# A change to a kernel

A Trainium2 kernel in raw Bass. Each change is traced through the code before it is run; then its result is given, and at the end why.

## The inputs

The reference program's inputs, by name, type and shape:

~~~text
x: float32 [4, 512, 256]
ctx_2048: float32 [4, 1024, 512]
mask_S_fk1: float32 [512]
mask_S_fk0: float32 [512]
L0_xattn_Wq: float32 [256, 1024]
L0_xattn_Wk: float32 [512, 1024]
L0_xattn_Wv: float32 [512, 1024]
L0_xattn_Wo: float32 [1024, 256]
L0_xattn_bo: float32 [256]
L0_xattn_token_indices_A: int32 [2]
L0_xattn_token_indices_B: int32 [2]
L1_xattn_wq: float32 [256, 256]
L1_xattn_wk: float32 [512, 64]
L1_xattn_wv: float32 [512, 64]
L1_xattn_wo: float32 [256, 256]
L1_xattn_norm_w: float32 [256]
L2_xattn_Wq: float32 [256, 1024]
L2_xattn_Wk: float32 [512, 1024]
L2_xattn_Wv: float32 [512, 1024]
L2_xattn_Wo: float32 [1024, 256]
L2_xattn_bo: float32 [256]
L2_xattn_token_indices_A: int32 [2]
L2_xattn_token_indices_B: int32 [2]
L3_xattn_Wq: float32 [256, 1024]
L3_xattn_Wk: float32 [512, 1024]
L3_xattn_Wv: float32 [512, 1024]
L3_xattn_Wo: float32 [1024, 256]
L3_xattn_bo: float32 [256]
L3_xattn_token_indices_A: int32 [2]
L3_xattn_token_indices_B: int32 [2]
~~~

## The kernel

This version passes the check below. Parts that the changes do not touch are left out, as marked.

~~~python
from contextlib import ExitStack
import concourse.bass as bass
from concourse import mybir
ALU = mybir.AluOpType
ACT = mybir.ActivationFunctionType
F32 = mybir.dt.float32
F16 = mybir.dt.float16
I32 = mybir.dt.int32
AX_X = mybir.AxisListType.X
P = 128
B, TQ, C = 4, 512, 256
TK, CT = 1024, 512
CQ, CK, KT, QT = C // P, CT // P, TK // P, TQ // P
LAYERS, PAIRS, HD, GD = 4, 8, 64, 16
STARTS = (0, PAIRS * B, (PAIRS + 4) * B, (2 * PAIRS + 4) * B)
N = (3 * PAIRS + 4) * B
GROUPED = 1
G0, G1 = STARTS[1], STARTS[2]
GH = 4
GV = 32
WIDE = (0, 2, 3)
HALF = 512
RING = 6
# ... lines 24 to 35 left out
FLAG_LO, FLAG_M, FLAG_GQ, FLAG_GK, FLAG_EPS, FLAG_GM, FLAG_G1 = range(7)
# ... lines 37 to 39 left out
def grouped(p):
    return G0 <= p < G1
def set_of(p):
    return p // B
# ... lines 44 to 57 left out
def has_values(p):
    return not G0 + B <= p < G1
def loads_before(w):
    return 3 * w - min(max(w - G0 // B, 0), (G1 - G0) // B)
def owner(n):
    p = max(q for q in range(n // KT + 1) if units(q) <= n)
    return p, n - units(p)
def first_of_wide(p):
    return p in (STARTS[i] for i in WIDE)
# ... lines 67 to 72 stand in the diff
def added(kt):
    return max(kt, 1)
def bank_users():
    users = []
    def then(kind, p, bank=None):
        users.append((kind, p, (1 - users[-1][2] if users else 0) if bank is None else bank))
    for s in range(-2, N + 1):
        now, nxt, far, past = 0 <= s < N, 0 <= s + 1 < N, 0 <= s + 2 < N, 0 <= s - 1 < N
        if not grouped(s):
            if rms_batch(s) is not None:
                then("ms", rms_batch(s))
            if past:
                if not grouped(s - 1):
                    then("pvb", s - 1)
                then("sum", s - 1)
            if far:
                then("k0", s + 2)
            if nxt and has_values(s + 1):
# ... lines 91 to 99 stand in the diff
                then("pva", s)
            if past:
# ... lines 102 to 135 stand in the diff
    if value > 0:
        eng.wait_ge(sem, value)
def build(nc, a, out):
    with ExitStack() as ctx:
        def sb(name, shape, dt):
            return ctx.enter_context(nc.sbuf_tensor(name, shape, dt))
        def sem(name):
            return ctx.enter_context(nc.semaphore(name))
        x32 = sb("x32", [P, CQ, B * TQ], F32)
# ... lines 145 to 159 left out
        ext_k = sb("ext_k", [P, 2, TK], F16)
# ... lines 161 to 173 left out
        sq = sb("sq", [P, CQ, TQ], F32)
        v_rms = sb("v_rms", [P, TQ], F32)
        y_rms = sb("y_rms", [P, TQ], F32)
        iota = sb("iota_sb", [P, TK], F16)
# ... lines 178 to 199 left out
        own_t = sq[:].rearrange("p c t -> p (c t)").bitcast(F16)[:, 0:TK]
        other_t = sq[:].rearrange("p c t -> p (c t)").bitcast(F16)[:, TK:2 * TK]
        ps_st = ctx.enter_context(nc.psum_tensor("ps_st", [P, 2, 2, TQ], F32))
        ps_sm = ctx.enter_context(nc.psum_tensor("ps_sm", [P, 2, HALF], F32))
# ... lines 204 to 216 left out
        s_ext_k = sem("s_ext_k")
# ... lines 218 to 220 left out
        s_xs = sem("s_xs")
# ... lines 222 to 248 left out
        s_x = sem("s_x")
        s_bias = sem("s_bias")
        s_bias_sb = sem("s_bias_sb")
        s_sq = sem("s_sq")
# ... lines 253 to 258 left out
        s_pv = sem("s_pv")
        s_g_o = sem("s_g_o")
        s_ones = sem("s_ones")
# ... lines 262 to 267 stand in the diff
        def bank(kind, p):
            return ps_j[:, place[kind, p], :]
        def values_of(p):
            b = batch_of(p)
            if grouped(p) and b >= 2:
# ... lines 273 to 279 stand in the diff
            return t[:, :, b * TQ:(b + 1) * TQ]
        block = ctx.enter_context(nc.Block())
        @block.sync
        def _(sp):
# ... lines 284 to 306 left out
            def load_group_values():
                sp.wait_ge(s_max, units(G0))
# ... lines 309 to 339 left out
        def _(pool):
            G = nc.gpsimd
            chain = [0]
            def link(ins):
                chain[0] += 1
                ins.then_inc(s_pool, 1)
                pool.wait_ge(s_pool, chain[0])
            def split_x(layer, b):
# ... lines 348 to 360 left out
                last = G.tensor_tensor(of_batch(xl, b), src, of_batch(xh, b), ALU.subtract)
                if layer != GROUPED:
                    link(last)
                    w = WIDE.index(layer)
                    for c in range(CQ):
                        xb = x32[:, c, b * TQ:(b + 1) * TQ]
                        last = G.tensor_scalar(xb, xb, bo[:, w * CQ + c:w * CQ + c + 1], None, ALU.add)
                last.then_inc(s_xs, 1)
            def add(p, kt):
                n = units(p) + kt
                total = acc[:, p % 2, :]
                pool.wait_ge(s_exp, n + 1)
                if kt == 1:
                    reaches(pool, s_sum, p - 1)
                    if G1 <= p < G1 + 2:
                        pool.wait_ge(s_pv, KT * (groups(p) + p - G1 - 1))
                    first = pt[:, (n - 1) % RING, :]
                else:
                    pool.wait_ge(s_acc, ADDS * wides(p) + kt - 1)
                    first = total
                G.tensor_tensor(total, first, pt[:, n % RING, :], ALU.add).then_inc(s_acc, 1)
# ... lines 382 to 385 left out
            def normalize(p):
# ... lines 387 to 392 left out
                G.tensor_tensor(o, o, rinv[:], ALU.mult).then_inc(s_o, 1)
            def output_lo(p):
                pool.wait_ge(s_o_h, p + 1)
                reaches(pool, s_out, 2 * p)
                G.tensor_tensor(o_l[:], o_un[:, p % 2, :], o_h[:], ALU.subtract).then_inc(s_o_l, 1)
            for s in range(-2, N + 1):
                now, far, past = 0 <= s < N, 0 <= s + 2 < N, 0 <= s - 1
                summing = now and not grouped(s)
                if far and layer_of(s + 2) != GROUPED and s + 2 - STARTS[layer_of(s + 2)] < B:
# ... lines 402 to 409 stand in the diff
                    add(s, 2)
# ... lines 411 to 417 stand in the diff
                    column_of_ones(s + 1, 1)
        @block.tensor
        def _(pe):
            MM = nc.tensor.matmul
            filled = [0]
            def take(kind, p):
# ... lines 424 to 427 left out
                if earlier:
# ... lines 429 to 443 left out
                    elif before in ("out0", "out1"):
                        pe.wait_ge(s_x, 2 * m + 1 + int(before[3]))
# ... lines 446 to 461 left out
            def project_k(p, half, part=None):
                b, r, w = batch_of(p), set_of(p) % 2, GK0 if grouped(p) else WK0
                keys = slice(half * HALF, (half + 1) * HALF)
                if part != 1:
                    pe.wait_ge(s_w_l, set_of(p) + 1)
# ... lines 467 to 475 left out
            def project_q(p, tile):
                b, r, n = batch_of(p), set_of(p) % 2, 2 * P if grouped(p) else P
                pe.wait_ge(s_xs, B * layer_of(p) + b + 1)
                dst = take(f"q{tile}", p)
                cols = [slice(WQ0 + c * n + tile * P, WQ0 + c * n + (tile + 1) * P) for c in range(CQ)]
                products(dst, [(w_h[:, r, cols[c]], w_l[:, r, cols[c]], of_batch(xh, b)[:, c], of_batch(xl, b)[:, c])
                               for c in range(CQ)]).then_inc(s_q, 1)
            def project_v(p, half):
# ... lines 484 to 490 left out
                for k in range(4):
                    kt = slice((half * 4 + k) * P, (half * 4 + k + 1) * P)
                    last = products(dst[:, k * P:(k + 1) * P],
                                    [(ctx_h[:, b, c, kt], ctx_l[:, b, c, kt], wh[:, c * P:(c + 1) * P],
                                      wl[:, c * P:(c + 1) * P]) for c in range(CK)])
                last.then_inc(s_v, 1)
            def project_out(p, c):
                pe.wait_ge(s_o_l, p + 1)
                pe.wait_ge(s_wo_l, set_of(p) + 1)
                dst = take(f"out{c}", p)
                cc = slice(c * P, (c + 1) * P)
                products(dst, [(wo_h[:, cc], wo_l[:, cc], o_h[:], o_l[:])]).then_inc(s_out, 1)
            def maxima(p, u):
# ... lines 504 to 506 left out
                    pe.wait_ge(s_k_l, 2 * p + 1 + half)
                    pe.wait_ge(s_q_l, queries(p) + 1 + tile)
                else:
# ... lines 510 to 520 stand in the diff
                dst = maxima_in(p, u)
                for h in range(2):
                    d = slice(h * HD, (h + 1) * HD)
                    last = MM(dst[:, h, :], queries_in(p, tile)[d, t * P:(t + 1) * P],
                              k_h[d, r, half * HALF:(half + 1) * HALF], start=True, stop=True)
                last.then_inc(s_max_mm, 1)
            def rows_of_maxima(p, tile):
                pe.wait_ge(s_nm16, p + 1)
                dst = take(f"nm{tile}", p)
                for t in range(QT):
                    cols = nmg_w[:, t, 2 * tile:2 * tile + 2, :] if grouped(p) else nm_w[:, t]
                    last = MM(dst[:, t * P:(t + 1) * P], cols.rearrange("p h n -> p (h n)"), ident[:], start=True,
                              stop=True)
                last.then_inc(s_nm, 1)
            def scores(p, i):
# ... lines 536 to 542 left out
                for side in range(2):
                    kt = 2 * i + side
# ... lines 545 to 550 left out
                pe.wait_ge(s_ext_k, 1 + WIDE.index(layer))
                buf = 1 if layer == 2 else 0
                for j in range(4):
                    kt, rows = 2 * i + j % 2, slice(32 * j, 32 * j + 32)
                    last = MM(ps_st[:, j % 2, j // 2, :], ext_k[rows, buf, kt * P:(kt + 1) * P], ext_q[rows, p % 2, :],
                              start=False, stop=True)
                    if j >= 2:
                        last.then_inc(s_st, 1)
            def group_scores(p, j):
                kt, tile, r = j // 2, j % 2, p % 3
# ... lines 561 to 566 left out
                for h in range(2):
                    d = slice(h * HD, (h + 1) * HD)
                    last = MM(ps_sm[:, h, :], k_h[d, r, kt * P:(kt + 1) * P], queries_in(p, tile)[d, :], start=True,
                              stop=True)
                last.then_inc(s_st, 1)
            def group_attend(p, kt):
# ... lines 573 to 577 left out
                for h in range(GH):
                    rows = slice(h * GV, (h + 1) * GV)
                    last = MM(bank("pv", p)[rows, :], values_of(p)[:, kt, g * GV:(g + 1) * GV],
                              pt[:, (units(p) + 2 * kt + h // 2) % RING, h % 2 * TQ:(h % 2 + 1) * TQ],
                              start=kt == 0, stop=kt == KT - 1)
                last.then_inc(s_pv, 1)
            def attend(p, part):
                pe.wait_ge(s_exp, units(p) + 4 * part + 4)
                pe.wait_ge(s_v_sb, values_before(p) + 1 + part)
                dst = take("pvb" if part else "pva", p)
                for k in range(4):
                    kt = part * 4 + k
                    for h in range(2):
                        last = MM(dst[h * HD:(h + 1) * HD, :], values_of(p)[:, kt, h * HD:(h + 1) * HD],
                                  pt[:, (units(p) + kt) % RING, h * TQ:(h + 1) * TQ], start=k == 0, stop=k == 3)
                last.then_inc(s_pvb if part else s_pva, 1)
            def sums(p):
                if grouped(p):
                    pe.wait_ge(s_g_o, groups(p) + 1)
                    MM(take("sum", p), sel[:], o_un[:, p % 2, :], start=True, stop=True).then_inc(s_sum, 1)
                    return
                pe.wait_ge(s_acc, ADDS * (wides(p) + 1))
                dst = take("sum", p)
                for h in range(2):
                    last = MM(dst[h * HD:(h + 1) * HD, :], ones[:], acc[:, p % 2, h * TQ:(h + 1) * TQ], start=True,
                              stop=True)
                last.then_inc(s_sum, 1)
            def mean_squares(b):
                pe.wait_ge(s_sq, b + 1)
                dst = take("ms", b)
                for c in range(CQ):
                    last = MM(dst, mean[:], sq[:, c, :], start=c == 0, stop=c == CQ - 1)
                last.then_inc(s_ms, 1)
            def bias_matrix(n):
                w, t, half = n // 8, n % 8 // 2, n % 2
                pe.wait_ge(s_ext_k, w + 1)
                buf = 1 if WIDE[w] == 2 else 0
                MM(take("bias", n), bias_q[0:32, t * P:(t + 1) * P], ext_k[0:32, buf, half * HALF:(half + 1) * HALF],
                   start=True, stop=True).then_inc(s_bias, 1)
            pe.wait_ge(s_const, 16 * (N_CONST - 1))
            pe.wait_ge(s_init, 1)
# ... lines 619 to 626 stand in the diff
                    peak()
# ... lines 628 to 725 stand in the diff
                else:
                    wide_slot(s)
        @block.scalar
        def _(act):
            A = nc.scalar.activation
            chain = [0]
            def link(ins):
                chain[0] += 1
                ins.then_inc(s_act, 1)
                act.wait_ge(s_act, chain[0])
            def context_hi(n):
                act.wait_ge(s_ctx_in[STAGE_OF[n]], 16 * (1 + STAGE_OF[:n].count(STAGE_OF[n])))
                keys = slice(n % 2 * HALF, (n % 2 + 1) * HALF)
                A(ctx_h[:, n // 2, :, keys], stage[STAGE_OF[n]], ACT.Copy).then_inc(s_ctx_h, 1)
            def weights_hi(w):
# ... lines 741 to 746 left out
                if layer_of_set(w) == GROUPED:
# ... lines 748 to 751 left out
                    A(w_h[:, r, cc], w_raw[:, cc], ACT.Copy, scale=WS).then_inc(s_w_h, 1)
                else:
                    A(w_h[:, r], w_raw[:], ACT.Copy, scale=WS).then_inc(s_w_h, 1)
            def group_values_hi():
                act.wait_ge(s_wv_in, 16)
                A(wv_h, wv_raw, ACT.Copy, scale=WS).then_inc(s_wv_h, 1)
            def wo_hi(w):
                act.wait_ge(s_wo_in, 16 * (w + 1))
                reaches(act, s_out, 2 * B * w)
                A(wo_h[:], wo_raw[:], ACT.Copy, scale=WS).then_inc(s_wo_h, 1)
            def keys_hi(p, half):
                r, keys = p % 3, slice(half * HALF, (half + 1) * HALF)
                act.wait_ge(s_k, 2 * p + 1 + half)
                reaches(act, s_st, units(p - 2))
                if grouped(p):
                    A(k_l[:, r, keys], bank(f"k{half}", p), ACT.Identity, bias=flags[:, FLAG_G1:FLAG_G1 + 1],
                      scale=flags[:, FLAG_GK:FLAG_GK + 1]).then_inc(s_k_h, 1)
                else:
                    A(k_h[:, r, keys], bank(f"k{half}", p), ACT.Copy, scale=1 / WS).then_inc(s_k_h, 1)
            def queries_hi(p, tile=0):
                act.wait_ge(s_q, queries(p) + 1 + tile)
                if grouped(p):
                    act.wait_ge(s_q_l, queries(p) + tile)
                    A(q_part[:], bank(f"q{tile}", p), ACT.Copy, scale=flags[:, FLAG_GQ:FLAG_GQ + 1]).then_inc(s_q_h, 1)
                else:
                    reaches(act, s_st, units(p - 2))
                    A(q_h[:, p % 3, :], bank("q0", p), ACT.Copy, scale=QS).then_inc(s_q_h, 1)
            def values(p, half):
# ... lines 780 to 784 left out
                elif G1 <= p < G1 + 2:
                    act.wait_ge(s_pv, KT * (groups(p - B) + 1))
# ... lines 787 to 790 left out
            def exponentials(p, j):
                n = units(p) + j
                act.wait_ge(s_st, n + 1)
                if n >= RING:
                    q, k = owner(n - RING)
                    if grouped(q):
                        act.wait_ge(s_pv, KT * groups(q) + k // 2 + 1)
# ... lines 798 to 803 left out
                A(pt[:, n % RING, :], src.rearrange("p h q -> p (h q)"), ACT.Exp).then_inc(s_exp, 1)
            def sums_out(p):
                act.wait_ge(s_sum, p + 1)
                reaches(act, s_o, p)
                A(rinv[:], bank("sum", p), ACT.Copy).then_inc(s_sum_sb, 1)
            def first_half_out(p):
                act.wait_ge(s_pva, wides(p) + 1)
                reaches(act, s_o_l, p - 1)
                A(o_un[:, p % 2, :], bank("pva", p), ACT.Copy).then_inc(s_pva_sb, 1)
            def group_out(p):
                act.wait_ge(s_pv, KT * (groups(p) + 1))
                reaches(act, s_o_l, p - 1)
                A(o_un[:, p % 2, :], bank("pv", p), ACT.Copy).then_inc(s_g_o, 1)
            def columns_of_maxima(p):
                reaches(act, s_nm, queries(p))
                if grouped(p):
                    act.wait_ge(s_comb, groups(p) + 1)
                    act.wait_ge(s_st, units(G0))
                    A(nmg_w.rearrange("p t h n -> p (t h) n"),
                      nmg_min.unsqueeze(2).broadcast_to([P, QT * GH, HD]), ACT.Copy).then_inc(s_nm16, 1)
                else:
                    act.wait_ge(s_max, units(p) + KT)
                    A(nm_w[:].rearrange("p t h n -> p (t h) n"),
                      nmx[:, 1].rearrange("p t h -> p (t h)").unsqueeze(2).broadcast_to([P, 2 * QT, HD]), ACT.Copy
                      ).then_inc(s_nm16, 1)
            def output_hi(p):
# ... lines 830 to 835 stand in the diff
                A(v_rms[:], bank("ms", b), ACT.Identity, bias=flags[:, FLAG_EPS:FLAG_EPS + 1]).then_inc(s_ms_sb, 1)
                act.wait_ge(s_ms_sb, b + 1)
                link(A(y_rms[:], v_rms[:], ACT.Ln))
                A(y_rms[:], y_rms[:], ACT.Exp, scale=-0.5).then_inc(s_rsqrt, 1)
            def bias_out(n):
                w, t, half = n // 8, n % 8 // 2, n % 2
                act.wait_ge(s_bias, n + 1)
                reaches(act, s_max, units(STARTS[WIDE[w]]) if WIDE[w] != 2 else 0)
                if WIDE[w] == 2:
                    act.wait_ge(s_v, values_before(G0 + B))
                A(bias_m[:, t, half * HALF:(half + 1) * HALF], bank("bias", n), ACT.Copy).then_inc(s_bias_sb, 1)
# ... lines 847 to 852 left out
            def wide_slot(s):
                now, nxt, far, past = 0 <= s < N, 0 <= s + 1 < N, 0 <= s + 2 < N, 0 <= s - 1 < N
                if s == -1:
# ... lines 856 to 863 stand in the diff
                    exponentials(s, 1)
                if rms_batch(s) is not None:
                    root_mean_squares(rms_batch(s))
                if s == G0 - 1:
                    group_values_hi()
                if past:
                    sums_out(s - 1)
                if far:
                    keys_hi(s + 2, 0)
                if now:
                    exponentials(s, 2)
                    exponentials(s, 3)
                if nxt and has_values(s + 1):
                    values(s + 1, 0)
                if past:
# ... lines 879 to 887 stand in the diff
                    if s % B == 0 and set_of(s) + 1 < N // B:
                        weights_hi(set_of(s) + 1)
                    first_half_out(s)
                    exponentials(s, 6)
                    exponentials(s, 7)
                if nxt and not grouped(s + 1):
# ... lines 894 to 909 stand in the diff
                    if i == 12:
                        queries_hi(s + 2)
                    if i == 14 and grouped(s + 2):
# ... lines 913 to 940 stand in the diff
                else:
                    wide_slot(s)
        @block.vector
        def _(dve):
            V = nc.vector
            chain = [0]
            def link(ins):
                chain[0] += 1
                ins.then_inc(s_dve, 1)
                dve.wait_ge(s_dve, chain[0])
            def split_lo(dst, src, scale, hi):
                return V.scalar_tensor_tensor(dst, src, scale, hi, ALU.mult, ALU.subtract)
            def flag(i):
                return flags[:, i:i + 1]
# ... lines 955 to 971 left out
                dve.wait_ge(s_wv_h, 1)
                split_lo(wv_l, wv_raw, WS, wv_h).then_inc(s_wv_l, 1)
# ... lines 974 to 996 stand in the diff
                to, hi = (k_h, k_l) if grouped(p) else (k_l, k_h)
                split_lo(to[:, r, keys], bank(f"k{half}", p), 1 / WS, hi[:, r, keys]).then_inc(s_k_l, 1)
            def queries_lo(p, tile=0):
                dve.wait_ge(s_q_h, queries(p) + 1 + tile)
                if grouped(p):
                    dve.wait_ge(s_st, units(p - 2))
                    split_lo(queries_in(p, tile), bank(f"q{tile}", p), GQS, q_part[:]).then_inc(s_q_l, 1)
                else:
                    split_lo(q_l[:, p % 3, :], bank("q0", p), QS, q_h[:, p % 3, :]).then_inc(s_q_l, 1)
            def maxima(p, u):
# ... lines 1007 to 1021 left out
                for h in range(2):
                    last = V.tensor_tensor_reduce(
# ... lines 1024 to 1026 left out
                last.then_inc(s_max, 1)
            def both_halves(p):
                dve.wait_ge(s_max, units(p + 1))
                dve.wait_ge(s_nm16, p)
                V.tensor_reduce(nmg_min, nmg[:].rearrange("p a t h -> p (t h) a"), AX_X, ALU.min
                                ).then_inc(s_comb, 1)
            def group_rows(p, tile):
                dve.wait_ge(s_nm, queries(p) + 1 + tile)
                q = queries_in(p, tile)
                V.scalar_tensor_tensor(q, bank(f"nm{tile}", p), flag(FLAG_GM), q, ALU.mult, ALU.add).then_inc(s_tile, 1)
# ... lines 1037 to 1041 left out
            def second_half(p):
                dve.wait_ge(s_pvb, wides(p) + 1)
                dve.wait_ge(s_pva_sb, wides(p) + 1)
                o = o_un[:, p % 2, :]
                V.tensor_tensor(o, bank("pvb", p), o, ALU.add).then_inc(s_o_un, 1)
            def reciprocal(p, part):
                dve.wait_ge(s_sum_sb, p + 1)
                r = rinv[:, part * 256:(part + 1) * 256]
                V.reciprocal(r, r).then_inc(s_rinv, 1)
            def add_out(p, c):
                dve.wait_ge(s_out, 2 * p + c + 1)
# ... lines 1053 to 1063 stand in the diff
                link(V.tensor_tensor(t_rms, y_rms[:], y_rms[:], ALU.mult))
                link(V.tensor_tensor(t_rms, t_rms, v_rms[:], ALU.mult))
                link(V.tensor_scalar(t_rms, t_rms, -0.5, 1.5, ALU.mult, ALU.add))
                link(V.tensor_tensor(y_rms[:], t_rms, y_rms[:], ALU.mult))
                for c in range(CQ):
                    last = V.tensor_tensor(sq[:, c, :], of_batch(x32, b)[:, c], y_rms[:], ALU.mult)
                last.then_inc(s_xn, 1)
# ... lines 1071 to 1076 left out
            link(V.tensor_tensor(tok_f[:], tok_f[:], tok_w, ALU.add))
            link(V.tensor_scalar(mask_t, mask_t, -1.0, 1.0, ALU.mult, ALU.add))
            link(V.tensor_scalar(mask_t, mask_t, -SUPPRESS, None, ALU.mult))
            link(V.tensor_copy(bias_q[:], mask_t))
            link(V.tensor_scalar(sq[:, 1, :], bias_q[:], flag(FLAG_LO), None, ALU.mult))
            V.tensor_tensor(bias_q[:], mask_t, sq[:, 1, :], ALU.subtract).then_inc(s_init, 1)
            context_lo(0)
# ... lines 1084 to 1097 stand in the diff
                    for n in range(4, 8):
                        context_lo(n)
                peak()
# ... lines 1101 to 1189 stand in the diff
                else:
                    wide_slot(s)
def constants(np):
# ... lines 1193 to 1195 left out
    flags[:, FLAG_M] = rows % 32 == 4
# ... lines 1197 to 1202 left out
    iota = np.tile(np.arange(TK, dtype=np.float16), (P, 1))
# ... lines 1204 to 1244 left out
~~~

## The check

Each version is built for the chip and then run in the instruction-level simulator with its race detector on. The run must end, and the outputs must be finite and agree with the reference within bounds. A version can fail by a data race, a semaphore race, a deadlock, NaN or inf, wrong values, a read of memory that it has not written, or a refusal by the build. The simulator fills memory that was never written with NaN and refuses most reads of bytes that still belong to an earlier tile. The race detector takes semaphore waits and drains, with what follows from them, as order. Queue order serves between TensorE's matmuls and transposes, except in the row-tile case below; on another engine it does not order a compute instruction's write after an earlier compute instruction's read, whatever the distance. It also counts as data races, when nothing orders them, two engines on one PSUM bank and 32-partition quadrant, reads included; two matmuls from different row tiles of one tiling mode into one bank and quadrant; and two Pool instructions in which different Q7 cores both read or both write the same 16 partitions, the cores being counted from each operand's start partition. A wait on an engine's compute instruction covers its earlier compute instructions. Most reads of SBUF or PSUM bytes last written under another tensor's name are refused, padding included.

## Change 1, to the kernel above

~~~diff
--- before.py
+++ after.py
@@ -67,6 +67,8 @@
 def rms_batch(s):
     b = s - (G0 - 2)
     return b if 0 <= b < B else None
+def late_queries(s):
+    return s in (G0 - 2, G0 - 1)
 def early_bias(s):
     i = s - (G1 - 2 - 7)
     return 8 + i if 0 <= i < 8 else None
@@ -91,9 +93,8 @@
                 then("v0", s + 1)
             if far:
                 then("k1", s + 2)
-                then("q0", s + 2)
-                if grouped(s + 2):
-                    then("q1", s + 2)
+                if not late_queries(s):
+                    then("q0", s + 2)
             if past:
                 then("out0", s - 1)
             if now:
@@ -102,34 +103,49 @@
                 then("out1", s - 1)
             if nxt and has_values(s + 1):
                 then("v1", s + 1)
+            if late_queries(s):
+                then("q0", s + 2)
+                then("q1", s + 2)
             if far and first_of_wide(s + 2):
                 for i in range(8):
                     then("bias", 8 * WIDE.index(layer_of(s + 2)) + i)
             if nxt and not grouped(s + 1):
                 then("nm0", s + 1)
             continue
-        if rms_batch(s) is not None:
+        if s == G0:
             then("ms", rms_batch(s), 1)
-        if not grouped(s - 1):
             then("pvb", s - 1, 0)
+            then("k0", s + 2, 1)
+            then("sum", s - 1, 0)
+        elif s > G0 + 1:
+            then("out1", s - 2, 1)
+        else:
+            then("ms", rms_batch(s), 1)
         then("nm0", s, 1)
         then("nm1", s, 1)
-        then("k0", s + 2, 1)
-        then("sum", s - 1, 0)
+        if s == G0:
+            then("out0", s - 1, 1)
+            then("out1", s - 1, 1)
+        else:
+            then("k0", s + 2, 1)
+            then("sum", s - 1, 0)
+        then("k1", s + 2, 1)
         then("pv", s, 0)
-        then("k1", s + 2, 1)
-        if has_values(s + 1):
+        if has_values(s + 1) and grouped(s + 1):
             then("v0", s + 1, 1)
         if early_bias(s) is not None:
             then("bias", early_bias(s), 1)
         then("q0", s + 2, 1)
-        if has_values(s + 1):
+        if has_values(s + 1) and grouped(s + 1):
             then("v1", s + 1, 1)
         if grouped(s + 2):
             then("q1", s + 2, 1)
-        then("out0", s - 1, 1)
-        then("out1", s - 1, 1)
-        if not grouped(s + 1):
+        if s > G0:
+            then("out0", s - 1, 1)
+        if s == G1 - 1:
+            then("out1", s - 1, 1)
+            then("v0", s + 1, 1)
+            then("v1", s + 1, 1)
             then("nm0", s + 1, 1)
     return users
 def reaches(eng, sem, value):
@@ -262,6 +278,7 @@
         s_wv_in = sem("s_wv_in")
         s_wv_h = sem("s_wv_h")
         s_wv_l = sem("s_wv_l")
+        s_tok = sem("s_tok")
         s_done = sem("s_done")
         order = bank_users()
         place = {(kind, p): bank for kind, p, bank in order}
@@ -273,7 +290,8 @@
                 return acc[:, b - 2, :].rearrange("p (k d) -> p k d", d=P)
             return v32[:, b if grouped(p) else p % 2]
         def maxima_in(p, u):
-            return ps_st[:, u % 2] if G0 < p <= G1 else ps_sm[:]
+            late = G0 < p <= G1 or p == G0 and u >= KT
+            return ps_st[:, u % 2] if late else ps_sm[:]
         def queries_in(p, tile):
             return (q_l if tile else q_h)[:, p % 3, :]
         def of_batch(t, b):
@@ -402,8 +420,6 @@
                     split_x(layer_of(s + 2), batch_of(s + 2))
                 if summing:
                     add(s, 1)
-                if rms_batch(s) is not None:
-                    split_x(GROUPED, rms_batch(s))
                 if past:
                     normalize(s - 1)
                 if summing:
@@ -411,7 +427,11 @@
                 if past:
                     output_lo(s - 1)
                 if summing:
-                    for kt in range(3, KT):
+                    add(s, 3)
+                if rms_batch(s) is not None:
+                    split_x(GROUPED, rms_batch(s))
+                if summing:
+                    for kt in range(4, KT):
                         add(s, kt)
                 if grouped(s + 1) and has_values(s + 1):
                     column_of_ones(s + 1, 0)
@@ -510,11 +530,11 @@
                     t, half, tile = u // 2, u % 2, 0
                     pe.wait_ge(s_k_h, 2 * p + 1 + half)
                     pe.wait_ge(s_q_h, queries(p) + 1)
-                if p == G0 + 1 and u < 2:
+                if p == G0 and KT <= u < KT + 2:
                     pe.wait_ge(s_exp, units(G0))
                 elif p == G1 + 1 and u == 0:
                     pe.wait_ge(s_exp, units(G1))
-                elif G0 < p <= G1:
+                elif G0 < p <= G1 or p == G0 and u >= KT:
                     pe.wait_ge(s_max, units(p) + u - 1)
                 else:
                     reaches(pe, s_max, units(p) + u)
@@ -619,8 +639,8 @@
             def wide_slot(s):
                 now, nxt, far, past = 0 <= s < N, 0 <= s + 1 < N, 0 <= s + 2 < N, 0 <= s - 1 < N
                 unit = [0]
-                def peak(extra=False):
-                    if nxt and (grouped(s + 1) or not extra):
+                def peak():
+                    if nxt:
                         maxima(s + 1, unit[0])
                         unit[0] += 1
                 def score_block(i):
@@ -628,98 +648,109 @@
                     if now:
                         scores(s, i)
                     peak()
-                if grouped(s - 1):
-                    group_attend(s - 1, 4)
-                    group_scores(s - 1, 12)
-                    group_scores(s - 1, 13)
-                    group_attend(s - 1, 5)
-                    group_scores(s - 1, 14)
-                    group_scores(s - 1, 15)
-                    group_attend(s - 1, 6)
-                    group_attend(s - 1, 7)
                 score_block(0)
                 if rms_batch(s) is not None:
                     mean_squares(rms_batch(s))
                 if past and not grouped(s - 1):
                     attend(s - 1, 1)
-                peak(True)
                 if past:
                     sums(s - 1)
                 if far:
                     project_k(s + 2, 0)
-                peak(True)
                 score_block(1)
                 if nxt and has_values(s + 1):
                     project_v(s + 1, 0)
-                peak(True)
                 if far:
                     project_k(s + 2, 1)
-                peak(True)
-                if far:
-                    project_q(s + 2, 0)
-                    if grouped(s + 2):
-                        project_q(s + 2, 1)
+                    if not late_queries(s):
+                        project_q(s + 2, 0)
                 score_block(2)
-                peak(True)
                 if past:
                     project_out(s - 1, 0)
                 if now:
                     attend(s, 0)
-                peak(True)
                 if past:
                     project_out(s - 1, 1)
                 score_block(3)
-                peak(True)
                 if nxt and has_values(s + 1):
                     project_v(s + 1, 1)
-                peak(True)
+                if late_queries(s):
+                    project_q(s + 2, 0)
+                    project_q(s + 2, 1)
                 if far and first_of_wide(s + 2):
                     for i in range(8):
                         bias_matrix(8 * WIDE.index(layer_of(s + 2)) + i)
                 if nxt and not grouped(s + 1):
                     rows_of_maxima(s + 1, 0)
+            def first_group_slot():
+                s = G0
+                maxima(s, 8)
+                maxima(s, 9)
+                mean_squares(rms_batch(s))
+                maxima(s, 10)
+                attend(s - 1, 1)
+                maxima(s, 11)
+                project_k(s + 2, 0, 0)
+                maxima(s, 12)
+                sums(s - 1)
+                maxima(s, 13)
+                project_k(s + 2, 0, 1)
+                maxima(s, 14)
+                maxima(s, 15)
             def group_slot(s):
-                for i in range(16):
-                    if grouped(s + 1):
+                first, last = s == G0, s == G1 - 1
+                if first:
+                    first_group_slot()
+                for i in range(20 if last else 16):
+                    if not last:
                         maxima(s + 1, i)
-                    elif i % 2 == 0:
+                    elif i < 16 and i % 2 == 0:
                         maxima(s + 1, i // 2)
                     if i >= 4:
                         group_scores(s, i - 4)
-                    elif grouped(s - 1):
+                    elif not first:
                         group_scores(s - 1, 12 + i)
-                    if i == 0:
-                        if rms_batch(s) is not None:
-                            mean_squares(rms_batch(s))
-                        if not grouped(s - 1):
-                            attend(s - 1, 1)
-                    if i < 8 and i % 2 == 0 and grouped(s - 1):
+                    if i == 0 and s == G0 + 1:
+                        mean_squares(rms_batch(s))
+                    if i < 8 and i % 2 == 0 and not first:
                         group_attend(s - 1, 4 + i // 2)
-                    if i in (1, 3):
-                        rows_of_maxima(s, i // 2)
+                    if i == 0 and s > G0 + 1:
+                        project_out(s - 2, 1)
+                    if i in (2, 3):
+                        rows_of_maxima(s, i - 2)
                     if i in (5, 6):
-                        project_k(s + 2, 0, i - 5)
-                    if i == 7:
+                        if first:
+                            project_out(s - 1, i - 5)
+                        else:
+                            project_k(s + 2, 0, i - 5)
+                    if i == 7 and not first:
                         sums(s - 1)
+                    if i in (8, 9):
+                        project_k(s + 2, 1, i - 8)
                     if i >= 8 and i % 2 == 0:
                         group_attend(s, i // 2 - 4)
-                    if i in (8, 9):
-                        project_k(s + 2, 1, i - 8)
                     if i == 10:
-                        if has_values(s + 1):
+                        if has_values(s + 1) and not last:
                             project_v(s + 1, 0)
                         if early_bias(s) is not None:
                             bias_matrix(early_bias(s))
                     if i == 11:
                         project_q(s + 2, 0)
-                    if i == 12 and has_values(s + 1):
+                    if i == 12 and has_values(s + 1) and not last:
                         project_v(s + 1, 1)
                     if i == 13 and grouped(s + 2):
                         project_q(s + 2, 1)
-                    if i >= 14:
-                        project_out(s - 1, i - 14)
-                if not grouped(s + 1):
+                    if i == 15 and not first:
+                        project_out(s - 1, 0)
+                    if last and i == 16:
+                        project_out(s - 1, 1)
+                    if last and i == 17:
+                        project_v(s + 1, 0)
+                if last:
+                    group_attend(s, 6)
+                    project_v(s + 1, 1)
                     rows_of_maxima(s + 1, 0)
+                    group_attend(s, 7)
             for s in range(-2, N + 1):
                 if grouped(s):
                     group_slot(s)
@@ -830,6 +861,10 @@
                 act.wait_ge(s_o, p + 1)
                 reaches(act, s_out, 2 * p)
                 A(o_h[:], o_un[:, p % 2, :], ACT.Copy).then_inc(s_o_h, 1)
+            def squares(b):
+                act.wait_ge(s_x, 2 * (G0 - B + b) + 2)
+                reaches(act, s_xs, B * GROUPED + b)
+                A(sq[:], of_batch(x32, b), ACT.Square).then_inc(s_sq, 1)
             def root_mean_squares(b):
                 act.wait_ge(s_ms, b + 1)
                 reaches(act, s_xn, b)
@@ -856,8 +891,6 @@
                     for n in range(4, 8):
                         context_hi(n)
                 if grouped(s - 1):
-                    for j in range(12, 16):
-                        exponentials(s - 1, j)
                     group_out(s - 1)
                 if now:
                     exponentials(s, 0)
@@ -879,9 +912,8 @@
                     output_hi(s - 1)
                 if far:
                     keys_hi(s + 2, 1)
-                    queries_hi(s + 2)
-                    if grouped(s + 2):
-                        queries_hi(s + 2, 1)
+                    if not late_queries(s):
+                        queries_hi(s + 2)
                 if now:
                     exponentials(s, 4)
                     exponentials(s, 5)
@@ -894,16 +926,26 @@
                     columns_of_maxima(s + 1)
                 if nxt and has_values(s + 1):
                     values(s + 1, 1)
+                if late_queries(s):
+                    queries_hi(s + 2)
+                    queries_hi(s + 2, 1)
+                if rms_batch(s + 1) is not None:
+                    squares(rms_batch(s + 1))
                 if far and first_of_wide(s + 2):
                     for i in range(8):
                         bias_out(8 * WIDE.index(layer_of(s + 2)) + i)
                 if now and s % B == 0:
                     wo_hi(set_of(s))
             def group_slot(s):
-                for i in range(16):
-                    if i == 7 and grouped(s - 1):
+                first, last = s == G0, s == G1 - 1
+                if first:
+                    root_mean_squares(rms_batch(s))
+                    sums_out(s - 1)
+                    keys_hi(s + 2, 0)
+                for i in range(20 if last else 16):
+                    if i == 7 and not first:
                         group_out(s - 1)
-                    if i == 8:
+                    if i == 8 and not first:
                         sums_out(s - 1)
                     if i == 10:
                         keys_hi(s + 2, 1)
@@ -913,28 +955,33 @@
                         queries_hi(s + 2, 1)
                     if i >= 4:
                         exponentials(s, i - 4)
-                    elif grouped(s - 1):
+                    elif not first:
                         exponentials(s - 1, 12 + i)
                     if i == 0:
                         columns_of_maxima(s)
-                    if i == 1 and rms_batch(s) is not None:
+                    if i == 1 and s == G0 + 1:
                         root_mean_squares(rms_batch(s))
-                    if i == 7:
+                    if i == (3 if first else 12):
+                        output_hi(s - 1)
+                    if i == 7 and not first:
                         keys_hi(s + 2, 0)
+                    if i == 9 and first:
+                        squares(rms_batch(s + 1))
                     if i == 10:
-                        if has_values(s + 1):
+                        if has_values(s + 1) and not last:
                             values(s + 1, 0)
                         if early_bias(s) is not None:
                             bias_out(early_bias(s))
-                    if i == 11:
-                        output_hi(s - 1)
-                    if i == 12 and has_values(s + 1):
+                    if i == 13 and has_values(s + 1) and not last:
                         values(s + 1, 1)
+                    if i == 18 and last:
+                        values(s + 1, 0)
                 if s % B == 0:
                     weights_hi(set_of(s) + 1)
                     wo_hi(set_of(s))
-                if not grouped(s + 1):
+                if last:
                     columns_of_maxima(s + 1)
+                    values(s + 1, 1)
             for s in range(-2, N + 1):
                 if grouped(s):
                     group_slot(s)
@@ -974,23 +1021,32 @@
             def wo_lo(w):
                 dve.wait_ge(s_wo_h, w + 1)
                 split_lo(wo_l[:], wo_raw[:], WS, wo_h[:]).then_inc(s_wo_l, 1)
-            def token_rows(w):
+            def token_rows(w, step):
                 buf = 1 if w == 1 else 0
                 if w == 1:
                     dve.wait_ge(s_init, 1)
                 elif w == 2:
                     dve.wait_ge(s_st, units(G0))
+                    dve.wait_ge(s_bias, 8)
                     dve.wait_ge(s_xs, 2 * B)
-                    dve.wait_ge(s_bias, 8)
+                if step:
+                    dve.wait_ge(s_tok, 4 * w + step)
                 def equal(i):
                     return tok_f[:, w, i:i + 1]
-                V.tensor_scalar(own_t, iota[:], equal(0), None, ALU.is_equal)
-                link(V.tensor_scalar(other_t, iota[:], equal(2), None, ALU.is_equal))
-                V.scalar_tensor_tensor(own_t, iota[:], equal(1), own_t, ALU.is_equal, ALU.max)
-                link(V.scalar_tensor_tensor(other_t, iota[:], equal(3), other_t, ALU.is_equal, ALU.max))
-                V.scalar_tensor_tensor(ext_k[:, buf, :], own_t, flag(FLAG_M), other_t, ALU.add, ALU.is_gt
-                                       ).then_inc(s_ext_k, 1)
-                dve.wait_ge(s_ext_k, w + 1)
+                if step == 0:
+                    last = V.tensor_scalar(own_t, iota[:], equal(0), None, ALU.is_equal)
+                elif step == 1:
+                    last = V.tensor_scalar(other_t, iota[:], equal(2), None, ALU.is_equal)
+                elif step == 2:
+                    last = V.scalar_tensor_tensor(own_t, iota[:], equal(1), own_t, ALU.is_equal, ALU.max)
+                elif step == 3:
+                    last = V.scalar_tensor_tensor(other_t, iota[:], equal(3), other_t, ALU.is_equal, ALU.max)
+                else:
+                    V.scalar_tensor_tensor(ext_k[:, buf, :], own_t, flag(FLAG_M), other_t, ALU.add, ALU.is_gt
+                                           ).then_inc(s_ext_k, 1)
+                    dve.wait_ge(s_ext_k, w + 1)
+                    return
+                last.then_inc(s_tok, 1)
             def keys_lo(p, half):
                 r, keys = p % 3, slice(half * HALF, (half + 1) * HALF)
                 dve.wait_ge(s_k_h, 2 * p + 1 + half)
@@ -1053,11 +1109,6 @@
                 reaches(dve, s_x, 2 * (p - B) + c + 1)
                 xs = x32[:, c, batch_of(p) * TQ:(batch_of(p) + 1) * TQ]
                 V.scalar_tensor_tensor(xs, bank(f"out{c}", p), 1 / (WS * VS), xs, ALU.mult, ALU.add).then_inc(s_x, 1)
-            def squares(b):
-                dve.wait_ge(s_x, 2 * (G0 - B + b) + 2)
-                reaches(dve, s_xs, B * GROUPED + b)
-                xb = of_batch(x32, b)
-                V.tensor_tensor(sq[:], xb, xb, ALU.mult).then_inc(s_sq, 1)
             def normed(b):
                 dve.wait_ge(s_rsqrt, b + 1)
                 dve.wait_ge(s_ms, b + 1)
@@ -1084,14 +1135,15 @@
             weights_lo(0)
             context_lo(1)
             dve.wait_ge(s_init, 1)
-            token_rows(0)
+            for step in range(5):
+                token_rows(0, step)
             context_lo(2)
             context_lo(3)
             def wide_slot(s):
                 now, nxt, far, past = 0 <= s < N, 0 <= s + 1 < N, 0 <= s + 2 < N, 0 <= s - 1 < N
                 unit = [0]
-                def peak(extra=False):
-                    if nxt and (grouped(s + 1) or not extra):
+                def peak():
+                    if nxt:
                         maxima(s + 1, unit[0])
                         unit[0] += 1
                 if s == -1:
@@ -1101,89 +1153,93 @@
                 peak()
                 if past and (s - 1) % B == 0:
                     wo_lo(set_of(s - 1))
-                peak(True)
+                for w, start in ((1, 8), (2, G1 + 4)):
+                    if start <= s < start + 5:
+                        token_rows(w, s - start)
                 if past and not grouped(s - 1):
                     second_half(s - 1)
-                if rms_batch(s) is not None:
-                    normed(rms_batch(s))
                 if s == G0 - 1:
                     group_values_lo()
                 if past:
                     reciprocal(s - 1, 0)
-                peak(True)
                 peak()
                 if far:
                     keys_lo(s + 2, 0)
                 peak()
                 if past:
                     reciprocal(s - 1, 1)
-                peak(True)
-                peak(True)
+                if rms_batch(s) is not None:
+                    normed(rms_batch(s))
                 if far:
                     keys_lo(s + 2, 1)
                 peak()
-                if far:
+                if far and not late_queries(s):
                     queries_lo(s + 2)
                 peak()
-                if far and grouped(s + 2):
-                    queries_lo(s + 2, 1)
+                if past:
+                    add_out(s - 1, 0)
                 if now and s % B == 0 and set_of(s) + 1 < N // B:
                     weights_lo(set_of(s) + 1)
-                peak(True)
-                peak(True)
-                if past:
-                    add_out(s - 1, 0)
                 peak()
                 if past:
                     add_out(s - 1, 1)
                 peak()
-                peak(True)
-                peak(True)
-                if nxt and grouped(s + 1):
-                    both_halves(s + 1)
-                if rms_batch(s + 1) is not None:
-                    squares(rms_batch(s + 1))
+                if late_queries(s):
+                    queries_lo(s + 2)
+                    queries_lo(s + 2, 1)
                 if nxt and not grouped(s + 1):
                     extra_rows(s + 1)
-                if s == 4:
-                    token_rows(1)
             def group_slot(s):
+                first, last = s == G0, s == G1 - 1
+                if first:
+                    maxima(s, 8)
+                    maxima(s, 9)
+                    maxima(s, 10)
+                    second_half(s - 1)
+                    maxima(s, 11)
+                    normed(rms_batch(s))
+                    maxima(s, 12)
+                    reciprocal(s - 1, 0)
+                    maxima(s, 13)
+                    reciprocal(s - 1, 1)
+                    maxima(s, 14)
+                    keys_lo(s + 2, 0)
+                    maxima(s, 15)
+                    both_halves(s)
                 for i in range(16):
-                    if i == 15:
-                        add_out(s - 1, 0)
-                    if grouped(s + 1):
-                        maxima(s + 1, i)
-                    elif i % 2 == 0:
-                        maxima(s + 1, i // 2)
-                    if i in (1, 3):
-                        group_rows(s, i // 2)
-                    if i == 1 and not grouped(s - 1):
-                        second_half(s - 1)
-                    if i == 3 and rms_batch(s) is not None:
-                        normed(rms_batch(s))
-                    if i == 5 and (s - 1) % B == 0:
-                        wo_lo(set_of(s - 1))
-                    if i == 7:
-                        keys_lo(s + 2, 0)
-                    if i in (8, 9):
-                        reciprocal(s - 1, i - 8)
+                    if i in (3, 4):
+                        group_rows(s, i - 3)
                     if i == 10:
                         keys_lo(s + 2, 1)
                     if i == 12:
                         queries_lo(s + 2)
                     if i == 14 and grouped(s + 2):
                         queries_lo(s + 2, 1)
-                if grouped(s + 1):
+                    if not last:
+                        maxima(s + 1, i)
+                    elif i % 2 == 0:
+                        maxima(s + 1, i // 2)
+                    if i == 0 and s > G0 + 1:
+                        add_out(s - 2, 1)
+                    if i == 3 and s == G0 + 1:
+                        normed(rms_batch(s))
+                    if i == 5 and (s - 1) % B == 0:
+                        wo_lo(set_of(s - 1))
+                    if i in (6, 7) and first:
+                        add_out(s - 1, i - 6)
+                    if i == 7 and not first:
+                        keys_lo(s + 2, 0)
+                    if i in (8, 10) and not first:
+                        reciprocal(s - 1, i // 2 - 4)
+                if not last:
                     both_halves(s + 1)
-                add_out(s - 1, 1)
+                if not first:
+                    add_out(s - 1, 0)
                 if s % B == 0:
                     weights_lo(set_of(s) + 1)
-                if rms_batch(s + 1) is not None:
-                    squares(rms_batch(s + 1))
-                if not grouped(s + 1):
+                if last:
+                    add_out(s - 1, 1)
                     extra_rows(s + 1)
-                if s == G0 + 8:
-                    token_rows(2)
             for s in range(-2, N + 1):
                 if grouped(s):
                     group_slot(s)
~~~

### Trace

**Step 1. The diff in order.**
- `late_queries(s)` is true for s = 30 and 31 (G0 = 32, G1 = 48).
- `bank_users` reorders the users of the two `ps_j` banks. Slot G0 gets its own list, and grouped `out1` moves to the next slot.
- New semaphore `s_tok`.
- `maxima_in` moves units 8..15 of p = 32 from `ps_sm` to `ps_st`.
- Pool: `split_x(GROUPED, ...)` moves from before `normalize` to after `output_lo` and `add(s, 3)`.
- PE: the waits of `maxima` change, the wide slot has 8 peaks, and there is a new `first_group_slot`. The group slot has 16 trips, or 20 for the last one.
- ACT: `squares` arrives from DVE and writes `sq`. `output_hi` goes to i = 3 (first) or i = 12, and `values` moves.
- DVE: `token_rows` becomes five steps over slots. `normed`, `queries_lo`, `add_out` and `reciprocal` move.

**Step 2. Peak counts.** PE `score_block` has a `peak()` on both sides of `scores`, so four blocks give 8. The DVE wide slot keeps two at the top, then one each after `reciprocal(s - 1, 0)`, `keys_lo(.., 0)`, `keys_lo(.., 1)`, `queries_lo`, `weights_lo` and `add_out(.., 1)`. That is also 8. Units 8..15 of p = 32 then appear once on PE (`first_group_slot`) and once on DVE (the `if first:` part). The counts agree.

**Step 3. Are the maxima in `ps_st` safe at G0?** Units 8 and 9 of p = 32 wait `s_exp >= units(G0)`, so all wide exponentials have read `ps_st`. Unit 10 waits `s_max >= units(32) + 9`, meaning unit 8 has been reduced, and unit 8 was in the same half. For p = 33, u = 0 waits `units(33) - 1`, so (32, 14) is done. Closed by `pe.wait_ge(s_max, units(p) + u - 1)`.

**Step 4. Token rows.** Each w gives four increments of `s_tok`, and step k waits `4 * w + k`. For w = 1, step 1 waits 5, which is step 0's increment. Step 4 waits 8, which covers both maxima. The slots are 8..12 and 52..56. `sq` serves the mean squares only in slots 29..33. `squares(0)` waits `s_x >= 58`, a DVE increment of slot 29, which covers slot 12. For w = 2, `dve.wait_ge(s_xs, 2 * B)` covers Pool's last read of `sq`. The first bias that needs `s_ext_k >= 3` is in slot 78. No fault here.

**Step 5. `squares` on ACT.** It is issued in slots 29, 30 and 31 for b = 0, 1, 2, and in slot 32 at i = 9 for b = 3. The last waits `s_x >= 64`, given by `add_out(31, 1)` on DVE at i = 7, and `s_xs >= 7`, given by Pool's split of batch 2 in slot 32. In that slot Pool needs `output_hi(31)`, which ACT issues at i = 3, before i = 9. This slot can proceed.

**Step 6. The moved split in the wide slots.** In slot 30 Pool runs add 1, `normalize(29)`, add 2, `output_lo(29)`, add 3, `split_x(GROUPED, 0)`, then adds 4..7. `project_q(32, 0)` waits `s_xs >= 4 + 0 + 1 = 5`. ACT issues `output_hi(29)` before the late `queries_hi(32)`, and PE's q projection comes after `attend(30, 0)`. Slot 31 is the same with `s_xs >= 6`. No cycle arises in either.

**Step 7. The moved split in slot 32.** `project_q(34, 0)` at i = 11 waits `s_xs >= 7`. Pool must first pass `output_lo(31)`, which needs `s_o_h >= 32` from `output_hi(31)`. The index is `3 if first else 12`, here 3, and `queries_hi(34)` comes at i = 12. ACT reaches the output first.

**Step 8. The same question in slot 33.** Here `first` is false and `rms_batch(33) = 3`. Does every engine get past the q projection?
- PE at i = 11: `project_q(35, 0)` runs `pe.wait_ge(s_xs, B * layer_of(p) + b + 1)` = 4 + 3 + 1 = 8.
- Increments of `s_xs` so far: four for layer 0 and three in slots 30, 31 and 32, total 7. The eighth is `split_x(GROUPED, 3)`, which Pool traces in slot 33.
- Pool in slot 33 is not summing: `normalize(32)`, `output_lo(32)`, then the split. `output_lo(32)` begins with `pool.wait_ge(s_o_h, p + 1)` = 33. Pool stands at that wait, so the split cannot issue.
- `s_o_h` reaches 33 only through ACT's `output_hi(32)`, issued under `if i == (3 if first else 12)`, that is i = 12.
- In the ACT loop body, the printed `if i == 12: queries_hi(s + 2)` stands above `if i >= 4: exponentials(...)`, and the `output_hi` line stands below both. So at i = 12 ACT meets `queries_hi(35)` first.
- `queries_hi(35)` begins with `act.wait_ge(s_q, queries(p) + 1 + tile)`. Exactly `queries(35)` increments precede it; the next is the end of `project_q(35, 0)` on PE, which is the instruction held at `s_xs >= 8`.

The cycle is PE `project_q(35, 0)` → Pool `split_x(GROUPED, 3)` → Pool `output_lo(32)` → ACT `output_hi(32)` → ACT `queries_hi(35)` → PE `project_q(35, 0)`.

**Step 9. Can anything break the cycle?** `batch_of` and `layer_of` are left out, but `squares` ties batch b to `G0 - B + b`, so p = 31 and p = 35 are batch 3, and `B * GROUPED + b` fixes the layer term. No other printed line increments `s_xs`, `s_o_h` or `s_q`. The waits stand in the instruction streams, so ACT cannot skip ahead to `output_hi`. The Trainium skill's debugging page names an unsatisfiable set of semaphore waits as a usual cause of a kernel-level hang. Before the change the split stood ahead of `normalize`, so it did not depend on `s_o_h` in the same slot. Timing cannot avoid the cycle.

**Step 10. Remaining places.** Later group slots have no `rms_batch`, so their q projections find `s_xs` at 8 already. In the last slot (47), DVE's `add_out(46, 1)` follows `add_out(46, 0)`, matching PE's order i = 15 then 16. The reuse waits inside `take` are partly left out and cannot be judged completely. No certain race was found in slots up to 33.

**Step 11. Weighing.** The cycle in slot 33 holds on every schedule, while nothing found before it is a certain fault. The forecast is that the run stops in slot 33, with PE, ACT and Pool waiting on one another for ever.

Verdict before the run: it deadlocks (chance of passing: 3 in 100).

### Result

The version deadlocked.

~~~text
DeadlockException: Deadlock detected!
simulate(): machine quiescent with 5 timeline(s) still parked — deadlock:
  Core 0: ACT waits for PE, PE waits for PL, PL waits for ACT.
  Core 0: ACT is stuck at I-38369 (EventSemaphore, just before kernel.py:806): s_q (Sem125) is 38 and must be >= 39. PE I-13461 (Matmult, kernel.py:480) would add 1, but comes 6 instructions after I-13455, where PE is stuck; 89 more instructions would add to it.
  Core 0: PE is stuck at I-13455 (EventSemaphore, just before kernel.py:480): s_xs (Sem121) is 7 and must be >= 8. PL I-1182 (TensorTensor, kernel.py:379) would add 1, but comes 4 instructions after I-1175, where PL is stuck; 8 more instructions would add to it.
  Core 0: PL is stuck at I-1175 (EventSemaphore, just before kernel.py:415): s_o_h (Sem146) is 32 and must be >= 33. ACT I-38376 (Activation, kernel.py:863) would add 1, but comes 5 instructions after I-38369, where ACT is stuck; 79 more instructions would add to it.
  Core 0: SP is stuck at I-139 (DMACopy, kernel.py:317): s_w_l (Sem113) is 10 and must be >= 11. DVE I-45764 (TensorScalarPtr, kernel.py:999) would add 1, but comes 113 instructions after I-45562, where DVE is stuck; 17 more instructions would add to it.
  Core 0: DVE is stuck at I-45562 (EventSemaphore, just before kernel.py:999): s_q_h (Sem126) is 38 and must be >= 39. ACT I-38370 (Activation, kernel.py:806) would add 1, but comes 1 instruction after I-38369, where ACT is stuck; 89 more instructions would add to it.
~~~

## Trying a fix

Step 8 found it: ACT holds `queries_hi(35)` at `s_q` 38 of 39, PE holds `project_q(35, 0)` at `s_xs` 7 of 8, and Pool holds `output_lo(32)` at `s_o_h` 32 of 33. `output_hi(32)` must precede `queries_hi(35)` on ACT.

~~~diff
--- before.py
+++ after.py
@@ -962,5 +962,5 @@
                     if i == 1 and s == G0 + 1:
                         root_mean_squares(rms_batch(s))
-                    if i == (3 if first else 12):
+                    if i == (3 if first else 11):
                         output_hi(s - 1)
                     if i == 7 and not first:
~~~

At i = 11 `output_hi(32)` needs only `s_o` at 33. DVE finishes `reciprocal(32, 1)` at i = 10, and PE issues `group_scores(33, 7)` before `project_q(35, 0)`, so ACT gets past `exponentials(33, 7)`. Pool can then split batch 3. The moved read waits for the same counts, so no race is added. The remaining risk is a second fault in the slots from 34 on or in left-out waits, which the deadlock kept from running. Chance of passing: 82 in 100.

The patched version passed the check.

The pass confirms that this cycle was the only fault the check finds; the patched version was not run on a chip. The patch cures it and gives up one part of the change: in the grouped slots after the first, `output_hi` is back at i = 11. Standing above `queries_hi` in trip 12 would also break the cycle. The try's "must precede" is too strong: putting Pool's `split_x(GROUPED, 3)` back ahead of `normalize(32)` would break the cycle as well, with ACT's order left as it was. The forecast's "needs only `s_o` at 33" is false: `reaches(act, s_out, 2 * p)` also asks for 64, reached in slot 32.

## Why change 1 failed

The rule comes from the code: each queue stops at its wait, so an increment that stands behind a wait in its own queue cannot help to satisfy that wait. Before the change two orders protected slot 33: `split_x` stood ahead of `normalize`, and `output_hi` at i = 11 stood ahead of `queries_hi` at i = 12. The change took away both. A chip would hang too (not run); the Trainium skill's debugging page names unsatisfiable semaphore waits as a usual cause.

The trace in hindsight. The forecast was right, and by the real cause. Step 8 decided it: its values and its five-link cycle are the reported ones. It named no count for the ACT wait. Recounted, `queries(35)` is 38, from 32 wide increments and 6 grouped ones, so the wait is for 39, as printed. One sentence of step 10 is false for slots 46 and 47: `project_q` there serves p = 48 and 49 of layer 2 and waits for `s_xs` 9 and 10, so 8 is not enough. Those increments come from the layer-2 `split_x` at the head of Pool's slot, which the change did not move. Step 9 rested partly on the left-out `batch_of` and `layer_of`; the stop at `s_xs` 7 against 8 settles that doubt. Step 10 left the reuse waits inside `take` open; the pass of the patched version shows no fault from them in the simulator. The trace named no second fault.

To carry over. When a producer is moved later in one queue behind a new wait, follow that wait through the other queues in every kind of slot, here the first grouped slot and the next one, and compare statement order inside the same loop trip.
